# Reordered setup work across the engines, column sums spread over the first units, adjacency loads issued in two later groups, and a tail alternating direct sums between two PSUM bank pairs

A Trainium2 kernel in raw Bass, reviewed for correctness before it was run.

## The reference

~~~python
import numpy as np
import jax
import jax.numpy as jnp
def _softmax(x, axis=-1):
    return jax.nn.softmax(x, axis=axis)
def _gelu(x):
    return jax.nn.gelu(x, approximate=True)
def _silu(x):
    return jax.nn.silu(x)
def _sigmoid(x):
    return jax.nn.sigmoid(x)
def _layernorm(x, axis=-1, eps=1e-05):
    m = jnp.mean(x, axis=axis, keepdims=True)
    v = jnp.var(x, axis=axis, keepdims=True)
    return (x - m) / jnp.sqrt(v + eps)
def _scatter_add(tgt, idx, src, axis=0):
    return tgt.at[idx].add(src)
def _segment_sum(src, seg, n):
    return jax.ops.segment_sum(src, seg, n)
kernel_name = 'mk_adj_preln_d2_adj_r2_6acee7'
def setup_inputs(seed: int=0):
    np.random.seed(seed)
    _w = jnp.asarray
    def _rec_inputs():
        import jax
        import jax.numpy as jnp
        _gk = jax.random.key(seed)
        x = -0.006082 + 1.001 * jax.random.normal(jax.random.fold_in(_gk, 1), (8192, 64), jnp.float32)
        _a = jax.random.bernoulli(jax.random.fold_in(_gk, 2), 0.00195312, (8192, 8192))
        adj = _a.astype(jnp.int32)
        return (x, adj)
    x, adj = _rec_inputs()
    def _L0_gnn_setup():
        import jax, jax.numpy as jnp
        import numpy as np
        ALPHA = 0.2
        NEG_INF = -9000000000000000.0
        key = jax.random.key(seed)
        k1, k2, k3, k4 = jax.random.split(key, 4)
        N, F_IN, F_OUT = (512, 64, 64)
        h = jax.random.normal(k1, (N, F_IN), dtype=jnp.float32)
        adj = jax.random.randint(k2, (N, N), 0, 2, dtype=jnp.int32)
        lim_W = 1.414 * np.sqrt(6.0 / (F_IN + F_OUT))
        W = jax.random.uniform(k3, (F_IN, F_OUT), minval=-lim_W, maxval=lim_W, dtype=jnp.float32)
        lim_a = 1.414 * np.sqrt(6.0 / (2 * F_OUT + 1))
        a = jax.random.uniform(k4, (2 * F_OUT, 1), minval=-lim_a, maxval=lim_a, dtype=jnp.float32)
        return {'h': h, 'adj': adj, 'W': W, 'a': a}
    _L0_gnn_all = _L0_gnn_setup()
    _L0_gnn_in = {k: v for k, v in _L0_gnn_all.items() if k in ('W', 'a')}
    del _L0_gnn_all
    def _L1_gnn_setup():
        import jax, jax.numpy as jnp
        import numpy as np
        N = 8192
        D = 64
        key = jax.random.key(seed)
        k1, k2, k3 = jax.random.split(key, 3)
        x = jax.random.normal(k1, (N, D), dtype=jnp.float32)
        adj_mat = jax.random.randint(k2, (N, N), 0, 2, dtype=jnp.int32)
        U = jax.random.normal(k3, (D, D), dtype=jnp.float32)
        return {'x': x, 'adj_mat': adj_mat, 'U': U}
    _L1_gnn_all = _L1_gnn_setup()
    _L1_gnn_in = {k: v for k, v in _L1_gnn_all.items() if k in ('U',)}
    del _L1_gnn_all
    return {'x': x, 'adj': adj, 'L0_gnn_W': _L0_gnn_in['W'], 'L0_gnn_a': _L0_gnn_in['a'], 'L1_gnn_U': _L1_gnn_in['U']}
def reference(x, adj, L0_gnn_W, L0_gnn_a, L1_gnn_U):
    import jax
    import jax.numpy as jnp
    def _L0_gnn_ref(h, adj, W, a):
        import jax, jax.numpy as jnp
        import numpy as np
        ALPHA = 0.2
        NEG_INF = -9000000000000000.0
        F_OUT = W.shape[1]
        Wh = h @ W
        a1, a2 = (a[:F_OUT, 0], a[F_OUT:, 0])
        e = (Wh @ a1)[:, None] + (Wh @ a2)[None, :]
        e = jax.nn.leaky_relu(e, negative_slope=ALPHA)
        scores = jnp.where(adj > 0, e, jnp.float32(NEG_INF))
        attention = jax.nn.softmax(scores, axis=1)
        h_prime = attention @ Wh
        return jax.nn.elu(h_prime)
    def _L1_gnn_ref(x, adj_mat, U):
        import jax, jax.numpy as jnp
        import numpy as np
        N = 8192
        D = 64
        a = adj_mat.astype(x.dtype)
        deg = a.sum(axis=0)
        agg = jnp.einsum('ji,jd->id', a, x)
        out = jax.nn.relu(agg @ U.T / deg[:, None])
        return out
    h = jnp.maximum(_layernorm(x, axis=-1), 0.0)
    x = x + _L0_gnn_ref(h, adj, L0_gnn_W, L0_gnn_a)
    h = jnp.maximum(_layernorm(x, axis=-1), 0.0)
    x = x + _L1_gnn_ref(h, adj, L1_gnn_U)
    return x
_drawn_inputs = setup_inputs
def setup_inputs(seed=0):
    import zlib
    import numpy as np
    out = dict(_drawn_inputs(seed))
    spreads = {}
    factors = {}
    for name, (base, spread) in spreads.items():
        noise = np.random.default_rng([zlib.crc32(name.encode()), seed]).standard_normal(out[name].shape)
        drawn = base * np.exp(spread * noise) if base else spread * noise
        out[name] = jnp.asarray(drawn.astype(out[name].dtype))
    for name, factor in factors.items():
        out[name] = (out[name] * factor).astype(out[name].dtype)
    return out
~~~

## The kernel before

This version passed the check below.

Parts that the change does not touch are left out, as marked.

~~~python
from contextlib import ExitStack
import concourse.bass as bass
from concourse import mybir
P = 128
N = 8192
D = 64
NB = N // P
B = 4
NS = NB // B
UNIT = 2048
UB = N // UNIT
UT = UNIT // P
NU = NB * UB
US = B * UB
SLOTS = 12
BODY = SLOTS * UB
LAG = US + 8
DIRECT = US + 3
ND = NU - DIRECT
NL = NU + LAG
DX = D + 1
VW = 2 * DX
QR = 3
GT = 2
HW = D + 1 + D
GW = GT * HW
STAGE = 4
EPS = 1e-5
SLOPE = 0.2
LOW = 2.0 ** 11
VMAX = 2.0 ** 14
HSCALE = 2.0 ** 11
# ... lines 33 to 38 left out
ALU = mybir.AluOpType
ACT = mybir.ActivationFunctionType
AX = mybir.AxisListType
def build(nc, x, adj, W, a, U, x1_dram, t_dram, out):
    with ExitStack() as ctx:
        signals = {}
        def sb(name, shape, dt):
            return ctx.enter_context(nc.sbuf_tensor(name, shape, dt))
        def sem(name):
            if name not in signals:
                signals[name] = ctx.enter_context(nc.semaphore(name))
            return signals[name]
        ring = sb("adj_ring", [P, SLOTS * N], F8)
        tb = sb("t_rows", [P, N], F32)
        V = sb("V", [P, NB, 2 * VW], F16)
        acc = sb("sums", [P, NB, DX], F32)
        Q = sb("coded", [P, QR, UNIT], BF16)
        M = sb("masks", [P, 2, 2, UNIT], BF16)
        stage = sb("stage", [P, STAGE, GT, HW], F32)
        att = sb("att", [P, B, 2, VW], F32)
        h2 = sb("h2", [P, 3, B, HW], F16)
        xb = sb("xb", [P, B, D], F32)
        p1 = sb("p1", [P, B, D], F32)
# ... lines 62 to 101 left out
        psT = ctx.enter_context(nc.psum_tensor("psT", [P, 4, 512], F32))
        psA = ctx.enter_context(nc.psum_tensor("psA", [P, 2, 512], F32))
        psL = ctx.enter_context(nc.psum_tensor("psL", [P, 2, 512], F32))
# ... lines 105 to 110 left out
        landed = [sem(f"adj_landed{i}") for i in range(SLOTS)]
        def after(eng, signal, count):
            if not isinstance(count, int) or count > 0:
                eng.wait_ge(signal, count)
# ... lines 115 to 117 left out
        def columns(v, lo, hi, width):
            return v[:, lo:hi].unsqueeze(2).broadcast_to([P, hi - lo, width])
        def groups(k, n):
            return [(g, slice(n // k * g, n // k * (g + 1))) for g in range(k)]
        block = ctx.enter_context(nc.Block())
        @block.sync
        def _(sp):
# ... lines 125 to 131 left out
            sp.dma_start(UU[:, D:P], U).then_inc(sem("u_landed"), 16)
            sp.wait_ge(sem("i_tT"), 1)
            sp.dma_start(t_dram, tT).then_inc(sem("t_stored"), 16)
            sp.wait_ge(sem("t_stored"), 16)
# ... lines 136 to 140 left out
            for s in range(NS):
# ... lines 142 to 146 left out
                if s < NS - 1:
                    sp.wait_ge(sem("p_x1"), s + 1)
                else:
                    sp.wait_ge(sem("l_x1"), 1)
                sp.dma_start(x1v[:, s], xb[:]).then_inc(sem("x1_stored"), 16)
            sp.wait_ge(sem("x1_stored"), 16 * NS)
            sp.wait_ge(l2_done, 2 * US * (NS - 2))
            sp.dma_start(x1s, x1_dram.rearrange("(b p) d -> p b d", p=P)).then_inc(sem("x1_back"), 16)
            ov = out.rearrange("(f b p) d -> p f b d", p=P, b=8)
# ... lines 156 to 160 left out
        def _(pool):
            def load(n):
                slot = n % SLOTS
                pool.dma_start(ring[:, slot * N:(slot + 1) * N], adj[n * P:(n + 1) * P, :],
                               max_dma_last_dim=8192).then_inc(landed[slot], 16)
            pool.memset(UTx[:], 0.0).then_inc(sem("i_zeros"), 1)
            pool.memset(ident[:], 0.0).then_inc(sem("i_zero"), 1)
            pool.memset(identf[:], 0.0).then_inc(sem("i_zero"), 1)
            pool.wait_ge(sem("i_zero"), 2)
            for m in (identf, ident):
                pool.affine_select(out=m[:], in_=m[:], compare_op=ALU.not_equal, fill=1.0, base=0,
                                   pattern=[[-1, P]], channel_multiplier=1).then_inc(sem("i_ident"), 1)
            for g in range(3):
                pool.wait_ge(sem(f"x_landed{g}"), 16)
            for n in range(B):
                load(n)
            pool.memset(h2[:], HSCALE).then_inc(sem("i_h2"), 1)
            for g in (1, 3):
                bl = slice(16 * g, 16 * g + 16)
                pool.wait_ge(sem("i_mean"), g + 1)
                pool.tensor_tensor(xs[:, bl, :], xs[:, bl, :], columns(mean0, bl.start, bl.stop, D),
                                   ALU.subtract).then_inc(sem("i_xc_pool"), 1)
            def v_product(c):
                tiles = slice(UT * c, UT * c + UT)
                if c >= 2:
                    pool.wait_ge(sem("v_lo2"), c - 1)
                pool.tensor_tensor(vt[c % 2][:, 1, :, 0:D], Wh[:, tiles, 0:D],
                                   columns(ev2, tiles.start, tiles.stop, D), ALU.mult).then_inc(sem("v_t2"), 1)
            def v_rest(c):
                tiles = slice(UT * c, UT * c + UT)
                pool.wait_ge(sem("v_t2"), c + 1)
                pool.wait_ge(sem("v_te2"), c + 1)
                pool.wait_ge(sem("v_hi2"), c + 1)
                pool.tensor_tensor(vt[c % 2][:, 1], vt[c % 2][:, 1], V[:, tiles, VW:VW + DX],
                                   ALU.subtract).then_inc(sem("v_rest2"), 1)
            pool.wait_ge(sem("i_ev"), 1)
            for c in (0, 2):
                v_product(c)
                v_product(c + 1)
                v_rest(c)
                v_rest(c + 1)
            pool.wait_ge(sem("i_mean_Wh"), 1)
            pool.wait_ge(sem("v_lo1"), 4)
            pool.wait_ge(sem("v_lo2"), 4)
            for n in range(B, SLOTS):
                load(n)
            pool.memset(acc[:], 0.0).then_inc(added, 1)
            def add(j):
                for g in (2 * j, 2 * j + 1):
                    ct = GT * (g % (NB // GT))
                    st = stage[:, g % STAGE]
                    pool.wait_ge(stage_ready, g + 1)
                    pool.wait_ge(added, 1 + 2 * max(0, g - NB // GT + 1))
                    pool.tensor_tensor(acc[:, ct:ct + GT, :], acc[:, ct:ct + GT, :], st[:, :, 0:DX],
                                       ALU.add).then_inc(added, 1)
                    pool.wait_ge(added, 1 + 2 * g + 1)
                    pool.tensor_tensor(acc[:, ct:ct + GT, 0:D], acc[:, ct:ct + GT, 0:D], st[:, :, DX:HW],
                                       ALU.add).then_inc(added, 1)
            flag, den, den_g, mean, rstd, recip, total, var = (small[:, i, :] for i in range(8))
            def over_d(v):
                return v.unsqueeze(2).broadcast_to([P, B, D])
            def post(s, k):
                def need(name):
# ... lines 224 to 226 left out
                def ts(out_, in_, c0, c1, op0, op1, name):
                    if c1 is None:
                        pool.tensor_scalar(out_, in_, c0, None, op0).then_inc(sem(name), 1)
                    else:
                        pool.tensor_scalar(out_, in_, c0, c1, op0, op1).then_inc(sem(name), 1)
                low, v = att[:, :, 1, 0:DX], att[:, :, 1, DX:VW]
# ... lines 233 to 283 left out
                if k == 6:
                    need("a_relu")
                    pool.wait_ge(sem("p_newton"), 12 * (s + 1))
                    hi, lo = h2[:, s % 3, :, 0:D], h2[:, s % 3, :, DX:HW]
                    pool.wait_ge(sem("i_h2"), 1)
                    if s >= 3:
                        pool.wait_ge(l2_done, 2 * US * (s - 2))
                    tt(hi, p1[:], over_d(rstd), ALU.mult, "p_hi")
                    tt(p2[:], p1[:], over_d(rstd), ALU.mult, "p_h")
# ... lines 293 to 295 left out
            for u in range(US, NL + 2):
# ... lines 297 to 300 left out
                if 0 <= j < ND:
                    add(j)
                if 0 <= s < NS - 1 and k >= 2:
                    post(s, k)
                if j >= 0 and j % US == US - 1 and B * (j // US) + SLOTS < NB:
                    pool.wait_ge(l2_done, 2 * US * (j // US + 1))
                    for n in range(B * (j // US) + SLOTS, B * (j // US) + SLOTS + B):
                        load(n)
            pool.wait_ge(sem("x1_back"), 16)
            for f in range(8):
                tiles = slice(8 * f, 8 * f + 8)
                pool.wait_ge(sem("f_rdeg"), f + 1)
                pool.tensor_scalar(rzero[:, tiles], rdeg[:, tiles], 0.0, 1.0, ALU.mult,
# ... lines 314 to 318 left out
        def _(dve):
# ... lines 320 to 330 left out
                for i in range(3):
                    need(name, 3 * i + 1)
                    dve.scalar_tensor_tensor(out=tmp, in0=y, scalar=-0.5, in1=y, op0=ALU.mult,
                                             op1=ALU.mult).then_inc(sem(name), 1)
                    need(name, 3 * i + 2)
                    dve.tensor_tensor(tmp, tmp, v, ALU.mult).then_inc(sem(name), 1)
                    need(name, 3 * i + 3)
                    dve.scalar_tensor_tensor(out=y, in0=tmp, scalar=1.5, in1=y, op0=ALU.add,
                                             op1=ALU.mult).then_inc(sem(name), 1)
            dve.memset(Wx, 0.0).then_inc(sem("i_zeros"), 1)
            dve.memset(m56, -ONE8).then_inc(sem("i_m56"), 1)
            dve.memset(ones, 1.0).then_inc(sem("i_ones"), 1)
            for g, bl in groups(4, NB):
                need(f"x_landed{g}", 16)
                dve.tensor_reduce(total0[:, bl], xs[:, bl, :], AX.X, ALU.add).then_inc(sem("i_sum"), 1)
                need("i_sum", g + 1)
                dve.tensor_scalar(mean0[:, bl], total0[:, bl], 1 / D, None, ALU.mult).then_inc(sem("i_mean"), 1)
                if g % 2 == 0:
                    need("i_mean", g + 1)
                    dve.tensor_tensor(xs[:, bl, :], xs[:, bl, :], columns(mean0, bl.start, bl.stop, D),
                                      ALU.subtract).then_inc(sem("i_xc_dve"), 1)
                if g == 0:
                    need("i_ps_WT")
                    dve.tensor_copy(WT2[:, 0:D], psA[0:D, 0, 0:D]).then_inc(sem("i_WT"), 1)
                    dve.tensor_copy(WT2[:, D:P], psA[0:D, 0, 0:D]).then_inc(sem("i_WT"), 1)
                    dve.tensor_tensor(Wsq, Wx[0:D, 0:D], Wx[0:D, 0:D], ALU.mult).then_inc(sem("i_Wsq"), 1)
                if g == 1:
                    need("i_ps_Wa")
                    dve.tensor_copy(Wx[0:D, D:D + 2], psA[0:D, 1, 0:2]).then_inc(sem("i_Wa"), 1)
                    dve.tensor_copy(Wx[D:P, 2 * D + 2:2 * D + 4], psA[D:P, 1, 0:2]).then_inc(sem("i_Wa"), 1)
            def Wh_out(g):
                need("i_ps_Wh", g + 1)
                dve.tensor_copy(Wh[:, 4 * g:4 * g + 4, :].rearrange("p b n -> p (b n)"),
                                psA[:, 0, 0:4 * (D + 2)]).then_inc(sem("i_Wh_even"), 1)
            for g, bl in groups(4, NB):
                if g:
                    Wh_out(4 * g - 2)
                Wh_out(4 * g)
                need("i_sq", g + 1)
                dve.tensor_reduce(var0[:, bl], sq[:, bl, :], AX.X, ALU.add).then_inc(sem("i_sumsq"), 1)
            need("i_ps_UT")
            dve.tensor_copy(UTx[0:D, 0:D], psL[0:D, 0, 0:D]).then_inc(sem("i_UT"), 1)
            dve.tensor_copy(UTx[D:P, D:P], psL[D:P, 0, 0:D]).then_inc(sem("i_UT"), 1)
            need("i_sumsq", 4)
            dve.tensor_scalar(var0, var0, 1 / D, EPS, ALU.mult, ALU.add).then_inc(sem("i_var"), 1)
            need("i_var")
            rsqrt(rstd0, var0, total0, "i_rstd")
            need("i_rstd", 10)
            dve.tensor_scalar(rs1, rstd0, VMAX * LOW, None, ALU.mult).then_inc(sem("i_rs"), 1)
            dve.tensor_scalar(rs2, rstd0, VMAX, None, ALU.mult).then_inc(sem("i_rs"), 1)
            i32 = mybir.dt.int32
            need("i_ps_norm")
            dve.tensor_reduce(t_max, psL[:, 1, 0:D], AX.X, ALU.max).then_inc(sem("i_g"), 1)
            need("i_g", 1)
            dve.tensor_scalar(t_max, t_max, 1e-30, None, ALU.max).then_inc(sem("i_g"), 1)
# ... lines 386 to 391 left out
            dve.tensor_scalar(g_inv, g_inv, 1 / 8.5, None, ALU.mult).then_inc(sem("i_g"), 1)
            Wh_out(14)
            need("i_Wh_even", 8)
            need("i_Wh_odd", 8)
            dve.tensor_tensor(t0, Wh[:, :, D + 1], rstd0, ALU.mult).then_inc(sem("i_t"), 1)
            need("i_t")
            dve.tensor_reduce(tm, t0, AX.X, ALU.max).then_inc(sem("i_tm"), 1)
            dve.tensor_tensor(s0, Wh[:, :, D], rstd0, ALU.mult).then_inc(sem("i_s"), 1)
            need("i_ps_tT")
            dve.tensor_copy(tT, psL[0:D, 0, 0:P]).then_inc(sem("i_tT"), 1)
            need("i_ps_tm")
            dve.tensor_reduce(stT, psL[0:1, 1, 0:P], AX.X, ALU.max).then_inc(sem("i_stT"), 1)
            need("i_s")
            dve.tensor_scalar(ns[:], s0, -1.0, None, ALU.mult).then_inc(sem("i_neg_s"), 1)
            need("i_ps_T")
            dve.tensor_scalar(neg_T, psL[:, 1, 0:1], -1.0, None, ALU.mult).then_inc(sem("i_neg_T"), 1)
            dve.tensor_scalar(neg_T2, psL[:, 1, 0:1], -SLOPE, None, ALU.mult).then_inc(sem("i_neg_T"), 1)
            dve.tensor_copy(t_max, psL[:, 1, 0:1]).then_inc(sem("i_tmax"), 1)
            need("i_tmax")
            dve.tensor_scalar(z, s0, t_max, 1.0 - SLOPE, ALU.add, ALU.mult).then_inc(sem("i_z"), 1)
            need("i_z")
            dve.tensor_scalar(alpha[:], z, 0.0, None, ALU.min).then_inc(sem("i_z_alpha"), 1)
            dve.tensor_scalar(beta[:], z, -1.0, 0.0, ALU.mult, ALU.min).then_inc(sem("i_z_beta"), 1)
            def coded(lap, r):
                lap, r, u, n, _ = place(lap, r)
# ... lines 417 to 458 left out
            def v_part(c):
                tiles, buf = slice(UT * c, UT * c + UT), vt[c % 2]
                if c >= 2:
                    need("v_lo1", c - 1)
                    need("v_lo2", c - 1)
                dve.tensor_scalar(buf[:, 1, :, D], e2[:, tiles], VMAX, None, ALU.mult).then_inc(sem("v_te2"), 1)
                dve.tensor_scalar(buf[:, 0, :, D], e1[:, tiles], VMAX * LOW, None, ALU.mult).then_inc(sem("v_t1"), 1)
                dve.tensor_tensor(buf[:, 0, :, 0:D], Wh[:, tiles, 0:D], columns(ev1, tiles.start, tiles.stop, D),
                                  ALU.mult).then_inc(sem("v_t1"), 1)
            def v_low(c):
                tiles = slice(UT * c, UT * c + UT)
                need("v_hi1", c + 1)
                need("v_t1", 2 * c + 2)
                dve.scalar_tensor_tensor(out=V[:, tiles, DX:VW], in0=V[:, tiles, 0:DX], scalar=-LOW,
                                         in1=vt[c % 2][:, 0], op0=ALU.mult, op1=ALU.add).then_inc(sem("v_lo1"), 1)
            def unit(lap, r, ahead=True, post_too=True):
                if ahead:
                    coded(lap, r + 2)
# ... lines 477 to 480 left out
            v_part(1)
            v_low(0)
            v_low(1)
            coded(0, 0)
            v_part(2)
            coded(0, 1)
            v_low(2)
            v_part(3)
            for r in range(BODY):
                unit(0, r, post_too=r >= US)
                if r == 0:
                    v_low(3)
                if r == 2:
                    need("i_ps_col")
                    dve.tensor_scalar(mean_col, ones[0:D, :], psL[0:D, 0, 0:1], 1 / N, ALU.mult,
                                      ALU.mult).then_inc(sem("i_mean_col"), 1)
                if r == 3:
                    need("i_ps_mean")
                    dve.tensor_scalar(meanW[:], psL[:, 0, 0:D], g_inv, 1.0, ALU.mult,
                                      ALU.mult).then_inc(sem("i_mean_Wh"), 1)
            with dve.Fori(1, NU // BODY) as lap:
                for r in range(BODY):
                    unit(lap, r)
            for r in range(NU % BODY):
                unit(NU // BODY, r, ahead=r + 2 < NU % BODY)
            steps = []
            def step(op):
                op.then_inc(sem("l_step"), 1)
                steps.append(op)
                need("l_step", len(steps))
            def over_d(v):
                return v.unsqueeze(2).broadcast_to([P, B, D])
            flag, den, den_g, mean, rstd, recip, total, var = (small[:, i, :] for i in range(8))
            v = att[:, :, 1, DX:VW]
            hi, lo = h2[:, (NS - 1) % 3, :, 0:D], h2[:, (NS - 1) % 3, :, DX:HW]
            need("h2_ready", NS - 1)
            need("att_ready", 2 * NB)
            step(dve.tensor_tensor(att[:, :, 0, :], att[:, :, 0, :], att[:, :, 1, :], ALU.add))
            step(dve.scalar_tensor_tensor(out=v, in0=att[:, :, 0, DX:VW], scalar=1 / LOW, in1=att[:, :, 0, 0:DX],
# ... lines 520 to 526 left out
            step(dve.tensor_tensor(p1[:], p1[:], over_d(recip), ALU.mult))
            dve.tensor_scalar(p2[:], p1[:], 0.0, None, ALU.min).then_inc(sem("l_mn"), 1)
            need("l_mn")
            step(dve.tensor_tensor(p1[:], p1[:], p2[:], ALU.subtract))
# ... lines 531 to 542 left out
            rsqrt(rstd, var, total, "l_rstd")
            need("l_rstd", 10)
            step(dve.scalar_tensor_tensor(out=p2[:], in0=p1[:], scalar=0.0, in1=over_d(rstd), op0=ALU.max, op1=ALU.mult))
            step(dve.tensor_scalar(hi, p2[:], HSCALE, None, ALU.mult))
            dve.scalar_tensor_tensor(out=lo, in0=p2[:], scalar=HSCALE, in1=hi, op0=ALU.mult,
                                     op1=ALU.subtract).then_inc(sem("h2_ready"), 1)
            def add(u):
                v = u - (NU - US)
                for part in range(2):
                    for i in range(2):
                        g = 2 * u + i
                        ct = GT * (g % (NB // GT))
                        bank = psT[:, 2 + i] if v > 0 and v % 2 else psL[:, i]
                        ps = bank[:, 0:GW].rearrange("p (t w) -> p t w", w=HW)
                        if part == 0:
                            need("l2_done", g + 1)
                            before = g - NB // GT
                            if before < 2 * ND:
                                need("added", 1 + 2 * (before + 1))
                            else:
                                need("f_added", before - 2 * ND + 1)
                            dve.tensor_tensor(acc[:, ct:ct + GT, :], acc[:, ct:ct + GT, :], ps[:, :, 0:DX],
                                              ALU.add).then_inc(sem("f_high"), 1)
                        else:
                            need("f_high", g - 2 * ND + 1)
                            to = acc[:, ct:ct + GT, 0:D] if v < 0 else fin[:, v // 2 % 2, ct % 8:ct % 8 + GT, :]
                            dve.tensor_tensor(to, acc[:, ct:ct + GT, 0:D], ps[:, :, DX:HW],
                                              ALU.add).then_inc(sem("f_added"), 1)
            for u in range(ND, NU - US):
                add(u)
            for f in range(9):
                if f < 8:
                    after(dve, sem("f_T"), f - 1)
                    add(NU - US + 2 * f)
                    add(NU - US + 2 * f + 1)
                if f < 8:
                    tiles = slice(8 * f, 8 * f + 8)
                    dve.reciprocal(rdeg[:, tiles], acc[:, tiles, D]).then_inc(sem("f_rdeg"), 1)
                if f:
                    tiles = slice(8 * f - 8, 8 * f)
                    need("f_z", f)
                    need("f_rdeg", f)
                    dve.tensor_tensor(outs[:, tiles, :], psA[:, (f - 1) % 2, :].rearrange("p (t d) -> p t d", t=8),
                                      columns(rdeg, tiles.start, tiles.stop, D), ALU.mult).then_inc(sem("f_mean"), 1)
                    need("f_mean", f)
# ... lines 588 to 591 left out
        def _(act):
            def need(name, count=1):
                act.wait_ge(sem(name), count)
            def wh_out(g):
                need("i_ps_Wh", g + 1)
                act.activation(Wh[:, 4 * g:4 * g + 4, :].rearrange("p b n -> p (b n)"),
                               psA[:, 1, 0:4 * (D + 2)], ACT.Copy).then_inc(sem("i_Wh_odd"), 1)
            xg = x.rearrange("(g b p) d -> g p b d", p=P, g=4)
            with nc.allow_non_contiguous_dma(reason="128 numbers"):
                act.dma_start(a12, a.rearrange("(t f) o -> f (t o)", t=2)).then_inc(sem("w_landed"), 16)
            for g in (1, 3):
                act.dma_start(xs[:, 16 * g:16 * g + 16, :], xg[g]).then_inc(sem(f"x_landed{g}"), 16)
            for g in range(8):
                need("i_ps_hT", g + 1)
                act.activation(hT[:, 4 * g:4 * g + 4, :].rearrange("p b n -> p (b n)"), psT[:, g % 4, :],
                               ACT.Relu).then_inc(sem("i_hT"), 1)
                if g:
                    wh_out(2 * g - 1)
                if g % 2:
                    bl = slice(8 * g - 8, 8 * g + 8)
                    need(("i_xc_dve", "i_xc_pool")[g // 2 % 2], g // 4 + 1)
                    act.activation(sq[:, bl, :], xs[:, bl, :], ACT.Square).then_inc(sem("i_sq"), 1)
            wh_out(15)
            need("i_neg_T", 2)
            act.activation(e2, t0, ACT.Exp, bias=neg_T2, scale=SLOPE).then_inc(sem("i_e"), 1)
            act.activation(e1, t0, ACT.Exp, bias=neg_T).then_inc(sem("i_e"), 1)
            def v_high(c):
                tiles, buf = slice(UT * c, UT * c + UT), vt[c % 2]
                need("v_t2", c + 1)
                need("v_te2", c + 1)
                act.activation(V[:, tiles, VW:VW + DX], buf[:, 1], ACT.Copy).then_inc(sem("v_hi2"), 1)
                need("v_t1", 2 * c + 2)
                act.activation(V[:, tiles, 0:DX], buf[:, 0], ACT.Copy, scale=1 / LOW).then_inc(sem("v_hi1"), 1)
            def v_low(c):
                tiles, buf = slice(UT * c, UT * c + UT), vt[c % 2]
                need("v_rest2", c + 1)
                act.activation(V[:, tiles, VW + DX:2 * VW], buf[:, 1], ACT.Copy, scale=LOW).then_inc(sem("v_lo2"), 1)
# ... lines 629 to 640 left out
            def mask1(lap, r):
                _, r, u, _, _ = place(lap, r)
                after(act, l1_done, u - 1)
                act.wait_ge(t_ready, u + 1)
                act.activation(M[:, r % 2, 0, :], pT[r % 2], ACT.Relu, bias=m56).then_inc(m1_ready, 1)
            def scaled(lap, r):
                _, r, u, n, s = place(lap, r - UB)
                act.wait_ge(l1_done, u + UB)
                if (r // UB) % B == 0:
                    after(act, sem("p_x1"), s)
                for k, factor in enumerate((alpha, beta)):
                    act.activation(att[:, (r // UB) % B, k, :], psA[:, (r // UB) % 2, VW * k:VW * k + VW],
                                   ACT.Copy, scale=factor[:, bass.ds(n, 1)]).then_inc(att_ready, 1)
            def staged(lap, r):
                _, r, u, _, _ = place(lap, r - 1 - LAG)
                for i in range(2):
                    act.wait_ge(l2_done, 2 * u + i + 1)
                    after(act, added, 1 + 2 * (2 * u + i - STAGE + 1))
                    act.activation(stage[:, (2 * r + i) % STAGE].rearrange("p t w -> p (t w)"),
                                   psL[:, i, 0:GW], ACT.Copy).then_inc(stage_ready, 1)
            def post(lap, r):
                s, k = place(lap, r)[4] - 1, r % US
# ... lines 663 to 667 left out
                if k == 5:
                    need("p_sq", s + 1)
                    act.activation(p1[:], p1[:], ACT.Relu, scale=HSCALE).then_inc(sem("a_relu"), 1)
            def unit(lap, r, first=False):
                mask1(lap, r)
# ... lines 673 to 696 left out
            for f in range(8):
                need("f_T", f + 1)
                after(act, sem("f_z"), f - 1)
                act.activation(aggT[:, f % 2, :], psT[:, f % 2, :], ACT.Copy).then_inc(sem("f_aggT"), 1)
        @block.tensor
        def _(pe):
# ... lines 703 to 705 left out
            need("w_landed", 48)
            pe.transpose(psA[0:D, 0, 0:D], Wx[0:D, 0:D], identf[0:D, 0:D]).then_inc(sem("i_ps_WT"), 1)
            need("i_WT", 2)
            pe.matmul(psA[:, 1, 0:2], WT2, a12, start=True, stop=True).then_inc(sem("i_ps_Wa"), 1)
            need("i_Wsq")
            need("i_ones")
            pe.matmul(psL[:, 1, 0:D], ones[0:D, :], Wsq, start=True, stop=True).then_inc(sem("i_ps_norm"), 1)
            need("u_landed", 32)
            pe.transpose(psL[:, 0, 0:D], UU, identf[0:D, 0:D]).then_inc(sem("i_ps_UT"), 1)
            def h_transposed(g):
                if g % 2 == 0:
                    need(("i_xc_dve", "i_xc_pool")[g // 2 % 2], g // 4 + 1)
                after(pe, sem("i_hT"), g - 3)
                for i in range(4):
                    last = pe.transpose(psT[:, g % 4, P * i:P * i + P],
                                        xs[:, 8 * g + 2 * i:8 * g + 2 * i + 2, :].rearrange("p b d -> p (b d)"),
                                        identf[:])
                last.then_inc(sem("i_ps_hT"), 1)
            h_transposed(0)
            for g in range(16):
# ... lines 726 to 731 left out
                if g >= 2:
                    need("i_Wh_odd" if g % 2 else "i_Wh_even", (g - 2) // 2 + 1)
                for i in range(2):
                    last = pe.matmul(psA[:, g % 2, i * 2 * (D + 2):(i + 1) * 2 * (D + 2)], hT[:, 2 * g + i, :], Wx,
                                     start=True, stop=True, skip_group_check=True)
                last.then_inc(sem("i_ps_Wh"), 1)
            need("i_t")
            need("i_UT", 2)
            pe.transpose(psL[0:D, 0, 0:P], t0, identf[:]).then_inc(sem("i_ps_tT"), 1)
            need("i_tm")
            need("i_g", 1)
            pe.transpose(psL[0:1, 1, 0:P], tm, identf[:]).then_inc(sem("i_ps_tm"), 1)
            need("i_stT")
            pe.matmul(psL[:, 1, 0:1], ones[0:1, :], stT, start=True, stop=True).then_inc(sem("i_ps_T"), 1)
            need("i_tT")
            for b in range(NB):
                last = pe.matmul(psL[0:D, 0, 0:1], Wh[:, b, 0:D], rstd0[:, b:b + 1], start=(b == 0), stop=(b == NB - 1))
            last.then_inc(sem("i_ps_col"), 1)
            def transposes(lap, r):
                _, r, u, _, _ = place(lap, r)
                pe.wait_ge(q_ready, u + 1)
                after(pe, m2_ready, u - 1)
                for i in range(UT):
                    last = pe.transpose(pT[r % 2][:, P * i:P * i + P], Q[:, r % QR, P * i:P * i + P], ident[:])
                last.then_inc(t_ready, 1)
            def attend(lap, r, first):
                _, r, u, n, _ = place(lap, r)
                c = r % UB
                if c == 0:
                    after(pe, att_ready, 2 * (n - 1))
                if first and r < UB:
                    need("v_lo1", r + 1)
                    need("v_lo2", r + 1)
                pe.wait_ge(m2_ready, u + 1)
                for i in range(UT):
                    for k in range(2):
                        last = pe.matmul(psA[:, (r // UB) % 2, VW * k:VW * k + VW],
                                         M[:, r % 2, k, P * i:P * i + P],
                                         V[:, UT * c + i, VW * k:VW * k + VW],
                                         start=(c == 0 and i == 0 and k == 0), stop=(c == UB - 1 and i == UT - 1),
                                         skip_group_check=True)
                last.then_inc(l1_done, 1)
            def sums_wait(lap, r):
                _, r, u, _, s = place(lap, r)
                if r % US == 0:
                    need("h2_ready", s + 1)
                    need("i_mean_Wh")
                if not isinstance(u, int):
                    pe.wait_ge(stage_ready, 2 * u)
                elif u <= ND:
                    after(pe, stage_ready, 2 * u)
                elif u <= NU - US:
                    pe.wait_ge(sem("f_added"), 2 * (u - ND))
                elif u == NU - US + 1:
                    pe.wait_ge(m2_ready, NU)
                else:
                    pe.wait_ge(sem("f_added"), 2 * (u - 1 - ND))
            def sum_bank(u, i):
                return psT[:, 2 + i] if isinstance(u, int) and u > NU - US and (u - NU + US) % 2 else psL[:, i]
            def sums(lap, r):
                _, r, u, _, _ = place(lap, r)
                s0 = (r // US) * B
                for i in range(2):
                    for t in range(GT):
                        ct = 2 * GT * (r % US) + GT * i + t
                        for b in range(B):
                            slot = s0 + b
                            last = pe.matmul(sum_bank(u, i)[:, HW * t:HW * t + HW],
                                             ring[:, slot * N + ct * P:slot * N + ct * P + P],
                                             h2[:, (r // US) % 3, b, :],
                                             start=(t == 0 and b == 0), stop=(b == B - 1), skip_group_check=True)
                    last.then_inc(l2_done, 1)
            def unit(lap, r, first=False, ahead=True):
                if ahead:
                    transposes(lap, r + 1)
                two = not first or r >= LAG
                if two:
                    sums_wait(lap, r - LAG)
                attend(lap, r, first)
                if two:
                    sums(lap, r - LAG)
            transposes(0, 0)
            for r in range(BODY):
                unit(0, r, first=True)
                if r == 2:
                    need("i_mean_col")
                    pe.matmul(psL[:, 0, 0:D], mean_col, identf[0:D, 0:D], start=True,
                              stop=True).then_inc(sem("i_ps_mean"), 1)
            with pe.Fori(1, NU // BODY) as lap:
                for r in range(BODY):
                    unit(lap, r)
            for r in range(NU % BODY):
                unit(NU // BODY, r, ahead=r + 1 < NU % BODY)
            for r in range(NU % BODY, NU % BODY + LAG - US):
                sums_wait(NU // BODY, r - LAG)
                sums(NU // BODY, r - LAG)
            for f in range(9):
                if f < 8:
                    r = NU % BODY - US + 2 * f
                    sums_wait(NU // BODY, r)
                    sums(NU // BODY, r)
                if f:
                    e = f - 1
                    need("f_added", 2 * (DIRECT - US) + 4 * f)
                    after(pe, sem("f_aggT"), e - 1)
                    for i in range(4):
                        last = pe.transpose(psT[:, e % 2, P * i:P * i + P],
                                            fin[:, e % 2, 2 * i:2 * i + 2, :].rearrange("p t d -> p (t d)"), identf[:])
                    last.then_inc(sem("f_T"), 1)
                if f < 8:
                    sums_wait(NU // BODY, r + 1)
                    sums(NU // BODY, r + 1)
                if f:
                    need("f_aggT", f)
                    after(pe, sem("f_mean"), e - 1)
                    if e == 0:
                        need("att_ready", 2 * NB)
                    for i in range(4):
                        last = pe.matmul(psA[:, e % 2, P * i:P * i + P], aggT[:, e % 2, P * i:P * i + P], UTx[:],
                                         start=True, stop=True, skip_group_check=True)
                    last.then_inc(sem("f_z"), 1)
INPUTS = ["x", "adj", "L0_gnn_W", "L0_gnn_a", "L1_gnn_U"]
def kernel(**inputs):
# ... lines 855 to 859 left out
    for name in INPUTS:
        arrays[name] = np.ascontiguousarray(inputs[name])
        args.append(nc.dram_tensor(name, arrays[name].shape, mybir.dt.from_np(arrays[name].dtype),
                                   kind="ExternalInput").ap())
    x1_dram = nc.dram_tensor("x1_dram", (N, D), F32, kind="Internal").ap()
    t_dram = nc.dram_tensor("t_dram", (NB, P), F32, kind="Internal").ap()
    out = nc.dram_tensor("out", (N, D), F32, kind="ExternalOutput").ap()
# ... lines 867 to 869 left out
~~~

## The change

The change shortens the start and the tail of a fused two-layer graph kernel. In the setup, VectorE evacuates Wh tiles between its mean passes, ScalarE starts squaring later, and GpSimd centres x before issuing most of its loads. The 64-step column sum of Wh moves into units 2 to 9 of the main loop, and loads 4 to 7 no longer wait for the mean. In the tail, VectorE takes 18 units directly from PSUM instead of 19, and these alternate between `psT[:, 2 + i]` and `psL[:, i]` from the first one on, so TensorE can fill one pair while the other is added.

~~~diff
--- before.py
+++ after.py
@@ -14,9 +14,9 @@
 US = B * UB
 SLOTS = 12
 BODY = SLOTS * UB
 LAG = US + 8
-DIRECT = US + 3
+DIRECT = US + 2
 ND = NU - DIRECT
 NL = NU + LAG
 DX = D + 1
 VW = 2 * DX
@@ -169,18 +169,21 @@
             pool.wait_ge(sem("i_zero"), 2)
             for m in (identf, ident):
                 pool.affine_select(out=m[:], in_=m[:], compare_op=ALU.not_equal, fill=1.0, base=0,
                                    pattern=[[-1, P]], channel_multiplier=1).then_inc(sem("i_ident"), 1)
-            for g in range(3):
-                pool.wait_ge(sem(f"x_landed{g}"), 16)
-            for n in range(B):
-                load(n)
-            pool.memset(h2[:], HSCALE).then_inc(sem("i_h2"), 1)
-            for g in (1, 3):
+            def centred(g):
                 bl = slice(16 * g, 16 * g + 16)
                 pool.wait_ge(sem("i_mean"), g + 1)
                 pool.tensor_tensor(xs[:, bl, :], xs[:, bl, :], columns(mean0, bl.start, bl.stop, D),
                                    ALU.subtract).then_inc(sem("i_xc_pool"), 1)
+            pool.memset(h2[:], HSCALE).then_inc(sem("i_h2"), 1)
+            centred(1)
+            pool.wait_ge(sem("x_landed2"), 16)
+            pool.wait_ge(sem("x_landed3"), 16)
+            load(0)
+            centred(3)
+            for n in range(1, B):
+                load(n)
             def v_product(c):
                 tiles = slice(UT * c, UT * c + UT)
                 if c >= 2:
                     pool.wait_ge(sem("v_lo2"), c - 1)
@@ -198,14 +201,16 @@
                 v_product(c)
                 v_product(c + 1)
                 v_rest(c)
                 v_rest(c + 1)
-            pool.wait_ge(sem("i_mean_Wh"), 1)
             pool.wait_ge(sem("v_lo1"), 4)
             pool.wait_ge(sem("v_lo2"), 4)
-            for n in range(B, SLOTS):
+            for n in range(B, 2 * B):
                 load(n)
             pool.memset(acc[:], 0.0).then_inc(added, 1)
+            pool.wait_ge(sem("i_mean_Wh"), 1)
+            for n in range(2 * B, SLOTS):
+                load(n)
             def add(j):
                 for g in (2 * j, 2 * j + 1):
                     ct = GT * (g % (NB // GT))
                     st = stage[:, g % STAGE]
@@ -339,8 +344,12 @@
                                              op1=ALU.mult).then_inc(sem(name), 1)
             dve.memset(Wx, 0.0).then_inc(sem("i_zeros"), 1)
             dve.memset(m56, -ONE8).then_inc(sem("i_m56"), 1)
             dve.memset(ones, 1.0).then_inc(sem("i_ones"), 1)
+            def Wh_out(g):
+                need("i_ps_Wh", g + 1)
+                dve.tensor_copy(Wh[:, 4 * g:4 * g + 4, :].rearrange("p b n -> p (b n)"),
+                                psA[:, 0, 0:4 * (D + 2)]).then_inc(sem("i_Wh_even"), 1)
             for g, bl in groups(4, NB):
                 need(f"x_landed{g}", 16)
                 dve.tensor_reduce(total0[:, bl], xs[:, bl, :], AX.X, ALU.add).then_inc(sem("i_sum"), 1)
                 need("i_sum", g + 1)
@@ -357,18 +366,20 @@
                 if g == 1:
                     need("i_ps_Wa")
                     dve.tensor_copy(Wx[0:D, D:D + 2], psA[0:D, 1, 0:2]).then_inc(sem("i_Wa"), 1)
                     dve.tensor_copy(Wx[D:P, 2 * D + 2:2 * D + 4], psA[D:P, 1, 0:2]).then_inc(sem("i_Wa"), 1)
-            def Wh_out(g):
-                need("i_ps_Wh", g + 1)
-                dve.tensor_copy(Wh[:, 4 * g:4 * g + 4, :].rearrange("p b n -> p (b n)"),
-                                psA[:, 0, 0:4 * (D + 2)]).then_inc(sem("i_Wh_even"), 1)
-            for g, bl in groups(4, NB):
-                if g:
+                if g >= 1:
+                    Wh_out(4 * g - 4)
                     Wh_out(4 * g - 2)
-                Wh_out(4 * g)
+            def sum_sq(g):
+                bl = slice(16 * g, 16 * g + 16)
                 need("i_sq", g + 1)
                 dve.tensor_reduce(var0[:, bl], sq[:, bl, :], AX.X, ALU.add).then_inc(sem("i_sumsq"), 1)
+            sum_sq(0)
+            sum_sq(1)
+            sum_sq(2)
+            sum_sq(3)
+            Wh_out(12)
             need("i_ps_UT")
             dve.tensor_copy(UTx[0:D, 0:D], psL[0:D, 0, 0:D]).then_inc(sem("i_UT"), 1)
             dve.tensor_copy(UTx[D:P, D:P], psL[D:P, 0, 0:D]).then_inc(sem("i_UT"), 1)
             need("i_sumsq", 4)
@@ -489,13 +500,13 @@
             for r in range(BODY):
                 unit(0, r, post_too=r >= US)
                 if r == 0:
                     v_low(3)
-                if r == 2:
-                    need("i_ps_col")
+                if r == 11:
+                    need("i_ps_col", NB // 8)
                     dve.tensor_scalar(mean_col, ones[0:D, :], psL[0:D, 0, 0:1], 1 / N, ALU.mult,
                                       ALU.mult).then_inc(sem("i_mean_col"), 1)
-                if r == 3:
+                if r == 14:
                     need("i_ps_mean")
                     dve.tensor_scalar(meanW[:], psL[:, 0, 0:D], g_inv, 1.0, ALU.mult,
                                       ALU.mult).then_inc(sem("i_mean_Wh"), 1)
             with dve.Fori(1, NU // BODY) as lap:
@@ -551,9 +562,9 @@
                 for part in range(2):
                     for i in range(2):
                         g = 2 * u + i
                         ct = GT * (g % (NB // GT))
-                        bank = psT[:, 2 + i] if v > 0 and v % 2 else psL[:, i]
+                        bank = psL[:, i] if (u - ND) % 2 else psT[:, 2 + i]
                         ps = bank[:, 0:GW].rearrange("p (t w) -> p t w", w=HW)
                         if part == 0:
                             need("l2_done", g + 1)
                             before = g - NB // GT
@@ -606,11 +617,11 @@
                 act.activation(hT[:, 4 * g:4 * g + 4, :].rearrange("p b n -> p (b n)"), psT[:, g % 4, :],
                                ACT.Relu).then_inc(sem("i_hT"), 1)
                 if g:
                     wh_out(2 * g - 1)
-                if g % 2:
-                    bl = slice(8 * g - 8, 8 * g + 8)
-                    need(("i_xc_dve", "i_xc_pool")[g // 2 % 2], g // 4 + 1)
+                if 3 <= g < 7:
+                    q, bl = g - 3, slice(16 * (g - 3), 16 * (g - 3) + 16)
+                    need(("i_xc_dve", "i_xc_pool")[q % 2], q // 2 + 1)
                     act.activation(sq[:, bl, :], xs[:, bl, :], ACT.Square).then_inc(sem("i_sq"), 1)
             wh_out(15)
             need("i_neg_T", 2)
             act.activation(e2, t0, ACT.Exp, bias=neg_T2, scale=SLOPE).then_inc(sem("i_e"), 1)
@@ -742,12 +753,15 @@
             need("i_g", 1)
             pe.transpose(psL[0:1, 1, 0:P], tm, identf[:]).then_inc(sem("i_ps_tm"), 1)
             need("i_stT")
             pe.matmul(psL[:, 1, 0:1], ones[0:1, :], stT, start=True, stop=True).then_inc(sem("i_ps_T"), 1)
-            need("i_tT")
-            for b in range(NB):
-                last = pe.matmul(psL[0:D, 0, 0:1], Wh[:, b, 0:D], rstd0[:, b:b + 1], start=(b == 0), stop=(b == NB - 1))
-            last.then_inc(sem("i_ps_col"), 1)
+            def column_sum(b):
+                if b == 0:
+                    need("i_tT")
+                for i in range(b, b + 8):
+                    last = pe.matmul(psL[0:D, 0, 0:1], Wh[:, i, 0:D], rstd0[:, i:i + 1], start=(i == 0),
+                                     stop=(i == NB - 1), skip_group_check=True)
+                last.then_inc(sem("i_ps_col"), 1)
             def transposes(lap, r):
                 _, r, u, _, _ = place(lap, r)
                 pe.wait_ge(q_ready, u + 1)
                 after(pe, m2_ready, u - 1)
@@ -777,18 +791,16 @@
                     need("h2_ready", s + 1)
                     need("i_mean_Wh")
                 if not isinstance(u, int):
                     pe.wait_ge(stage_ready, 2 * u)
-                elif u <= ND:
-                    after(pe, stage_ready, 2 * u)
-                elif u <= NU - US:
-                    pe.wait_ge(sem("f_added"), 2 * (u - ND))
-                elif u == NU - US + 1:
+                elif u < ND or u == ND + 1:
+                    after(pe, stage_ready, min(2 * u, 2 * ND))
+                elif u == ND:
                     pe.wait_ge(m2_ready, NU)
                 else:
                     pe.wait_ge(sem("f_added"), 2 * (u - 1 - ND))
             def sum_bank(u, i):
-                return psT[:, 2 + i] if isinstance(u, int) and u > NU - US and (u - NU + US) % 2 else psL[:, i]
+                return psT[:, 2 + i] if isinstance(u, int) and u >= ND and (u - ND) % 2 == 0 else psL[:, i]
             def sums(lap, r):
                 _, r, u, _, _ = place(lap, r)
                 s0 = (r // US) * B
                 for i in range(2):
@@ -812,9 +824,11 @@
                     sums(lap, r - LAG)
             transposes(0, 0)
             for r in range(BODY):
                 unit(0, r, first=True)
-                if r == 2:
+                if 2 <= r < 2 + NB // 8:
+                    column_sum(8 * (r - 2))
+                if r == 12:
                     need("i_mean_col")
                     pe.matmul(psL[:, 0, 0:D], mean_col, identf[0:D, 0:D], start=True,
                               stop=True).then_inc(sem("i_ps_mean"), 1)
             with pe.Fori(1, NU // BODY) as lap:
~~~

## The check

The check is the build for the chip, then a run in the instruction-level simulator with its race detector on. The run must end, and the outputs must be finite and agree with the reference within bounds. The ways it can end:

A. it passes
B. a data race: two accesses to the same memory (SBUF, PSUM or DRAM) that nothing orders, a PSUM bank conflict among them
C. a semaphore race: a wait that different increments can meet, or an increment or clear that is not ordered with a wait and can change what the wait sees
D. deadlock or hang: instructions wait on each other for ever, whether the build finds the cycle, the simulator stops, or the run times out
E. NaN or inf turns up in an output or on the way
F. wrong values: finite, but they differ from the reference by more than the check allows
G. a read of memory that was never written or still holds another tile's data, or an access out of bounds
H. the build refuses the kernel: no space, an operand or instruction that the hardware rules do not allow, or a check of the builder such as low-precision accumulation
I. the chip stops the program with an error

## The review, before the run

Constants: NU=256, US=16, BODY=48, LAG=24, DIRECT=18, ND=238. The direct units are 238 to 255.

**Adjacency ring (least trusted).** Loads 4 to 7 and `memset(acc)` now run after `v_lo1`/`v_lo2` alone, while `column_sum` still reads `Wh` and `rstd0` until unit 9. `ones` is read until VectorE's r == 11, `mean_col` by TensorE at r == 12, and `g_inv` at r == 14. The old wait on `i_mean_Wh` before load 4 suggests that some setup buffers lie in the ring. The split is safe only if none of these lies in slots 4 to 7 or in `acc`. The allocation lines are not shown.
- `Wh` takes 64·66·4 = 16896 bytes if it is fp32, so it cannot fit inside `acc` (16640 bytes). `vt` would fill `acc` exactly, and it is dead after `v_lo`.
- An fp32 `xs` and `sq` would fill four slots exactly, which would put `Wh` at slot 8. The `2 * B` split fits that layout, but this is inference.

**Column sum in `psL` bank 0.** `need("i_tT")` precedes the first write. With `first and r < LAG`, no `sums` touches psL in units 2 to 9, so the accumulation is not disturbed. Only i == 0 has start. `i_ps_col` rises eight times and VectorE waits for `NB // 8` = 8. The mean matmul waits for `i_mean_col`. The first `sums`, at r = 24, waits for `i_mean_Wh`.

**Deadlock around the mean.**
- VectorE at r = 11 needs TensorE's unit 9, which needs q and masks that VectorE has already produced.
- TensorE's unit 12 needs `coded(0, 13)`, issued in VectorE's unit 11, and mask 12, from VectorE's unit 12.
- VectorE's unit 14 calls `coded(0, 16)`, the first use of slot 4. Load 4 is ahead of GpSimd's `i_mean_Wh` wait, so there is no cycle.
- Slot 8 is first needed at r = 30. GpSimd's main loop starts at u = 16.

**Setup order.**
- The even Wh tiles go out as 0,2 / 4,6 / 8,10 / 12 / 14, which is all eight.
- Before `Wh_out(2)`, `i_mean` is 2, so `centred(1)` can run. Before `Wh_out(6)`, `i_xc_dve` is 2. Before `Wh_out(10)`, `i_mean` is 4.
- With `h_transposed` one group ahead, every wait is met. The hidden lines of that TensorE loop set the look-ahead. A call `h_transposed(g + 1)` in every iteration would need `i_xc_pool` 2 before Wh 6 and would block. One call per pair of Wh groups fits the surrounding code better.
- Squares q = 0..3 run at g = 3..6. `sum_sq(3)` needs ScalarE's `wh_out(11)`, hence Wh 11, which does not depend on `Wh_out(12)`.
- The early `h2` memset still signals `i_h2` before the h2 writes. `centred(1)` gets x's landing through `i_mean`.

**Tail banks.** `sum_bank` and VectorE's `bank` agree: 238 uses psT, 239 psL, 240 psT.
- Unit 238 waits for `m2_ready` NU, after which the transposed masks in psT are consumed. TensorE already waited for that count in its last `attend`, so this cannot block.
- Unit 239 waits for `stage_ready` 476, meaning that all staged reads of psL are done.
- Unit 240 waits for `f_added` 2 (unit 238) and 241 for 4. In general `2 * (u - 1 - ND)` covers unit u−2, the previous user of the pair.
- psT banks 0 and 1 carry the final transposes, which are disjoint from banks 2 and 3.
- `need("f_added", 2 * (DIRECT - US) + 4 * f)` gives 8 at f = 1, which is units 238 to 241.

**Accumulator.** GpSimd handles g < 476. VectorE's g = 508 to 511 have `before` 476 to 479 and wait for `f_added` 1 to 4. Earlier ones wait on `added`. These formulas follow ND. ScalarE's hidden tail must stage through unit 237. A literal bound there would leave `stage_ready` at 474 and hang unit 239, but the named constant makes a derived bound likely.

**Numerics.** The column sum keeps its order. Only one unit moves from the staged to the direct path. No shape or dtype changes.

Chances: A 0.70, B 0.12, C 0.02, D 0.08, E 0.01, F 0.03, G 0.02, H 0.01, I 0.01.
Forecast: A.

## The result

The version passed the check.

## Which parts matter

Each of these was run through the same check:

- the change without its part at lines 183 to 208 (from `def v_product(c):`) of the kernel before: deadlocked ("DeadlockException: Deadlock detected! / simulate(): machine quiescent with 39 timeline(s) still parked — deadlock: /   core 0 I-192: parked on SemWait { wait: SyncWait { sync_type: semaphore, id: 143, ant_name: Some("i_ev"), wait_mode: sem_ge_imm, wait_value: Some(1), wait_reg: None }, receive_overhead_ns: 35 }")

## Why

**Evidence.** The full change passed with the race detector on. One partial run exists, and it tests less than its line range suggests.

**The partial run.** Counting lines in the kernel before, 183 is `def v_product(c):` and 208 is `def add(j):`. The diff inserts text directly in front of both, so the part most likely holds the calls `centred(1)` and `centred(3)`, `load(0)` to `load(3)`, the `h2` memset and the moved `i_mean_Wh` wait.
- The printed stop supports this. Had only the text after the `v_rest` calls been undone, nothing up to `pool.wait_ge(sem("i_ev"), 1)` would differ from the passing version, and no engine could be stuck on `i_ev` at 1.
- With the calls gone, `centred` is defined and never run, so `i_xc_pool` stays 0. TensorE's `h_transposed(2)` waits for `i_xc_pool` 1, and no instruction gives it.
- In GpSimd's code the centring stood before the `i_ev` wait. Here it is absent, and GpSimd parks at `i_ev`. This is a missing producer, not a cycle. The increment of `i_ev` itself is in lines left out.

**The moved mean.** The part-removed run does not isolate the move of the `i_mean_Wh` wait.
- VectorE raises `i_mean_Wh` after `unit(0, 14)`, and that unit first calls `coded(0, 16)`. With UB = 4, unit 16 is the first to use row block 4, which is slot 4.
- In the new GpSimd code `load(4)` stands before the `i_mean_Wh` wait, so the block can land. Slot 8 is first needed by `coded(0, 32)`, in unit 30.
- Keeping the old wait in front of all loads from 4 on would close a cycle: VectorE in unit 14 waits for slot 4, while GpSimd waits, ahead of `load(4)`, for a signal VectorE gives after that unit. Not run; the body of `coded` is left out.

**The column sum.** TensorE runs `column_sum` after units 2 to 9, eight increments in all, and VectorE waits for `need("i_ps_col", NB // 8)`, which is 8.
- With the default count of 1, this wait would be met after the first 8 of the 64 matmuls. Whether another wait in VectorE's units up to 11 would still order its read behind the rest is in lines left out (not run).
- With VectorE's wait left at r == 2, TensorE could not finish: unit 9 needs `m2_ready` 10, which, by the review's reading that VectorE makes these masks in its own units, comes after that wait (not run; the increment is in lines left out).
- The group stays open across eight units. The Trainium skill's page "PSUM — Partial Sum Buffer" says that a new start in the same bank and quadrants clears the written-bits. No other group starts in `psL` bank 0 before `i_mean_col`, and `sums` begins only at r = 24.

**The tail banks.** `sum_bank` and VectorE's `bank` use the same parity of u − ND: 238 in psT, 239 in psL, then alternating.
- Unit 238 waits for `m2_ready` NU, as the old tail did at its first use of psT.
- Unit 239 waits for `min(2 * u, 2 * ND)` = 476. Without the `min` it would ask for 478, which staging of 238 units never gives (not run).
- From 240 on, `2 * (u - 1 - ND)` requires VectorE to have finished unit u − 2, the last user of the pair. `f_added` rises by 2 a unit, so the count is exact.

**The setup order.** ScalarE squares quarter q at g = q + 3 and waits for `i_xc_dve` 1, `i_xc_pool` 1, `i_xc_dve` 2 and `i_xc_pool` 2 in turn. VectorE copies Wh 0, 2, 4, 6, 8, 10, then sums squares, then takes 12 and later 14. No group is left out.

**Not settled.** Which setup buffers share bytes with slots 4 to 7 is in lines left out. The clean run says only that no conflict was found there.

## On a chip

The pass leaves open whether the earlier loads and the alternating tail save time: the skill page "SBUF — State Buffer" says that DMAs issued from GpSimd can be starved of descriptors while VectorE runs a 2-port mode. In the code printed, each load raises `landed[slot]` on completion, so a late load should cost time rather than correctness, though the waits on `landed` are in lines left out.

## The review in hindsight

The forecast was right. A step it rested on was the order around the mean: "Load 4 is ahead of GpSimd's `i_mean_Wh` wait, so there is no cycle." It counted from `coded(0, 16)` to slot 4, and from slot 8 to r = 30. The tail was worked out just as far, with 476 for unit 239 and `f_added` 2 for unit 240.

There is one real slip. The review says "Only one unit moves from the staged to the direct path." `DIRECT` falls from `US + 3` to `US + 2`, so unit 237 moves the other way, from direct to staged. The counts used elsewhere in the review (ND = 238, 476 staged halves) are correct, so the slip changed nothing.

It named the ring overlap as the least trusted place, with a layout it called inference. The pass agrees with that layout but does not prove it.

## What to carry to other kernels

When a loop is turned into a helper with separate calls, count the increments its calls give against every wait on that semaphore; the run without the part at lines 183 to 208 deadlocked on `i_ev`, which fits a helper defined and never called. When a signal is moved later, list what the waiting engine issues after its wait, and check that the signalling engine needs none of it before it signals. When a run with a part left out fails, read which wait it printed before saying which line of the part was needed.
